# A change to a kernel

A Trainium2 kernel in raw Bass. Each change is traced through the code before it is run; then its result is given, and at the end why.

## The inputs

From the reference program:

~~~python
kernel_name = 'mk_gps_d2_gnn_r32_3c14df'
~~~

The reference program's inputs, by name, type and shape:

~~~text
x: float32 [3125, 256]
src: int32 [50000]
dst: int32 [50000]
L0_gnn_W: float32 [256, 256]
L0_gnn_att_src: float32 [256]
L0_gnn_att_dst: float32 [256]
L0_gnn_bias: float32 [256]
L0_gnn_W_ih: float32 [1024, 256]
L0_gnn_W_hh: float32 [1024, 256]
L0_mix_w_qkv: float32 [256, 768]
L0_mix_b_qkv: float32 [768]
L0_mix_kln_g: float32 [32]
L0_mix_kln_b: float32 [32]
L0_mix_vln_g: float32 [32]
L0_mix_vln_b: float32 [32]
L0_mix_w1: float32 [256, 256]
L0_mix_b1: float32 [256]
L0_mix_w2: float32 [256, 256]
L0_mix_b2: float32 [256]
L0_ffn_gate_w: float32 [256, 8]
L0_ffn_gate_b: float32 [8]
L0_ffn_W1: float32 [8, 256, 512]
L0_ffn_b1: float32 [8, 512]
L0_ffn_W2: float32 [8, 512, 256]
L0_ffn_b2: float32 [8, 256]
L1_gnn_W: float32 [256, 256]
L1_gnn_attn_l: float32 [8, 32]
L1_gnn_attn_r: float32 [8, 32]
L1_mix_Wqkv: float32 [256, 768]
L1_mix_Wproj: float32 [256, 256]
L1_mix_bproj: float32 [256]
L1_mix_ln_g: float32 [256]
L1_mix_ln_b: float32 [256]
L1_mix_Wg1: float32 [256, 64]
L1_mix_bg1: float32 [64]
L1_mix_Wg2: float32 [64, 256]
L1_mix_bg2: float32 [256]
L1_ffn_Wg: float32 [256, 8]
L1_ffn_bg: float32 [8]
L1_ffn_W1: float32 [8, 256, 512]
L1_ffn_b1: float32 [8, 512]
L1_ffn_W2: float32 [8, 512, 256]
L1_ffn_b2: float32 [8, 256]
~~~

## The kernel

This version passes the check below. Parts that the changes do not touch are left out, as marked.

~~~python
from contextlib import ExitStack
import concourse.bass as bass
from concourse import mybir
F32 = mybir.dt.float32
I32 = mybir.dt.int32
ALU = mybir.AluOpType
ACT = mybir.ActivationFunctionType
AX = mybir.AxisListType
MAX = bass.bass_isa.ReduceOp.max
N, E = 3125, 50000
P, NT = 125, 25
D = 256
KD = D // 128
HEADS, HC = 8, 32
NE, HID = 8, 512
KH = HID // 128
EPS = 1e-5
SLOPE = 0.2
# ... lines 19 to 23 left out
WIN = 2
GE = WIN * 128
NG = (E + NT * (GE - 1)) // GE + 1
# ... lines 27 to 33 left out
        self.eng, self.sem, self.per = eng, sem, per
# ... lines 35 to 47 left out
    def sem(self, name):
        self.sems.append(self.nc.alloc_semaphore(name))
        return self.sems[-1]
# ... lines 51 to 61 left out
def valid(t):
    return not isinstance(t, int) or 0 <= t < NT
def pipelined(eng, body, lag, slots=2):
# ... lines 65 to 75 left out
def row_of(t3, t):
    return t3[:, bass.ds(t, 1), :].rearrange("p a d -> p (a d)")
# ... lines 78 to 105 left out
def edge_tables(nc, m, src, dst, x, jobs):
    with Stage(nc) as c:
        def sb(n, s, d=F32):
            return c.enter_context(nc.sbuf_tensor(n, s, d))
        def sem(n):
            return c.sem(n)
# ... lines 112 to 131 left out
        loaded, chain, counted, summed = sem("edge_loaded"), sem("edge_chain"), sem("edge_counted"), sem("edge_summed")
        joined, stored, setup, tabled, turned = sem("edge_joined"), sem("edge_stored"), sem("edge_setup"), sem("edge_tabled"), sem("edge_turned")
# ... lines 134 to 136 left out
        with nc.Block() as block:
# ... lines 138 to 212 left out
            def _(pe):
# ... lines 214 to 217 left out
                for h in range(2):
                    for x in range(2):
                        at = (h * 2 + x) * 128
# ... lines 221 to 223 left out
def order_edges(nc, m, c, unordered, pairs, dstf, first):
    def sb(n, s, d=F32):
        return c.enter_context(nc.sbuf_tensor("order_" + n, s, d))
# ... lines 227 to 234 left out
    low_set, chain, owned, ranked, placed, moved, gone, go = [
        c.sem("order_" + n) for n in ("low_set", "chain", "owned", "ranked", "placed", "moved", "gone", "go")]
    def flags(eng):
        _, r = nc.values_load_multi_w_load_instructions(unordered[0:1, 0:2], engines=[eng.engine], min_val=0, max_val=P)
# ... lines 239 to 308 left out
    def sb(n, s):
        return c.enter_context(nc.sbuf_tensor(n, s, F32))
# ... lines 311 to 352 left out
def weights0_turned(nc, m):
    wn, an, gn = m.wn, m.an, m.gn
    with Stage(nc) as c2:
        mean = c2.enter_context(nc.sbuf_tensor("w0_mean", [128, 2 * HEADS], F32))
        turned, kept, chain = [c2.sem("w0_" + n) for n in ("turned", "kept", "chain")]
        with nc.Block() as block:
            @block.tensor
            def _(pe):
# ... lines 361 to 367 left out
                for k in range(KD):
                    for u in range(6):
                        at = 2 + 2 * k + u // 4
# ... lines 371 to 388 left out
def load_edges(nc, m, eng, edges_in, lo, hi):
    S = len(edges_in)
    def load(b, first):
        _, e0 = nc.values_load_multi_w_load_instructions(m.gtab[0:1, 1, bass.ds(b * S, S)], engines=[eng.engine],
                                                         min_val=0, max_val=E)
# ... lines 394 to 403 left out
def edge_columns(nc, m):
    with Stage(nc) as c, nc.sbuf_tensor("edge_tiles", [1, NG], F32) as tiles, nc.Block() as block:
        copied, spread, chain = c.sem("edge_tiles_copied"), c.sem("edge_tiles_spread"), c.sem("edge_local_chain")
# ... lines 407 to 420 left out
class GateHidden:
    def __init__(self, nc, m, c):
        def sb(n, s):
            return c.enter_context(nc.sbuf_tensor("gate_" + n, s, F32))
# ... lines 425 to 428 left out
        (self.chain, self.varred, self.powered, self.rows3, self.turned, self.scaled, self.made, self.bent) = [
            c.sem("gate_" + n) for n in ("chain", "varred", "powered", "rows3", "turned", "scaled", "made", "bent")]
# ... lines 431 to 442 left out
    def vector(self, v, t, s):
        m = self.m
        if valid(t):
            wait_count(v, self.turned, t - 1)
            v.tensor_scalar(self.x3[:, s, :], row_of(m.xs, t), self.scale3[:, bass.ds(t, 1)], self.shift3[:, bass.ds(t, 1)],
                            ALU.mult, ALU.add).then_inc(self.rows3, 1)
        if valid(t - 1):
            v.wait_ge(self.turned, t)
# ... lines 451 to 455 left out
    def tensor(self, pe, t, s):
        m = self.m
        if valid(t):
# ... lines 459 to 462 left out
            ins.then_inc(self.turned, 1)
# ... lines 464 to 474 left out
def node_tables(nc, m, tag, H, with_gate=False, edge_part=None):
    W = D + 2 * H
    C = 5
    with Stage(nc) as c:
        def sb(n, s):
            return c.enter_context(nc.sbuf_tensor(tag + n, s, F32))
        def sem(n):
            return c.sem(tag + n)
# ... lines 483 to 485 left out
        chain, normed, added, turned, staged, rowed, row_kept, ones_set, stored = [
            sem(n) for n in ("_chain", "_normed", "_added", "_turned", "_staged", "_rowed", "_row_kept", "_ones_set", "_stored")]
        edges_in = [sem(f"_edges_in{s}") for s in range(8)] if edge_part else []
        gate = GateHidden(nc, m, c) if with_gate else None
        with nc.Block() as block:
# ... lines 491 to 495 left out
            def _(v):
                if with_gate:
                    gate.vector_start(v)
                v.scalar_tensor_tensor(shift[:, :], m.mean[:, :], -1.0, m.rstd[:, :], ALU.mult, ALU.mult).then_inc(chain, 1)
                v.wait_ge(chain, 1)
                if H == 1:
                    v.memset(m.acc[:, :, D + 1:D + 2], 1.0).then_inc(ones_set, 1)
                def body(t, s):
                    if valid(t):
                        wait_count(v, turned, t - 1)
                        v.tensor_scalar(xn[:, s, :], row_of(m.xs, t), m.rstd[:, bass.ds(t, 1)], shift[:, bass.ds(t, 1)],
                                        ALU.mult, ALU.add).then_inc(normed, 1)
                    if valid(t - 3):
                        v.wait_ge(rowed, t - 2)
                        v.tensor_copy(row_of(m.adm[:, :, 0:H], t - 3), m.bank[3 - s][0:P, D + H:W])
                        v.tensor_copy(row_of(m.acc[:, :, 0:D + H], t - 3), m.bank[3 - s][0:P, 0:D + H]).then_inc(row_kept, 1)
                    if valid(t) and not with_gate:
                        v.wait_ge(normed, t + 1)
                        x_t = row_of(m.xs, t)
                        v.tensor_tensor(x_t, x_t, xn[:, s, :], ALU.add).then_inc(added, 1)
# ... lines 516 to 519 left out
            def _(a):
                def body(t, s):
                    if valid(t):
                        a.wait_ge(turned, t + 1)
                        wait_count(a, rowed, t - 1)
                        a.activation(xst[:, s, :, :], by_feature(m.bank[s]), ACT.Copy)
                        a.activation(m.xT[:, :, tile_cols(t)], by_feature(m.bank[s]), ACT.Copy).then_inc(staged, 1)
                    if with_gate:
                        gate.scalar(a, t, s)
                pipelined(a, body, 3 if with_gate else 0)
            @block.tensor
            def _(pe):
                def body(t, s):
                    if valid(t):
                        pe.wait_ge(normed, t + 1)
                        wait_count(pe, staged, t - 1)
                        for k in range(KD):
                            ins = pe.transpose(m.bank[s][:, k * 128:k * 128 + P], xn[:, s, k * 128:(k + 1) * 128], m.ident[0:P, 0:P])
                        ins.then_inc(turned, 1)
                    if valid(t - 2):
                        pe.wait_ge(staged, t - 1)
# ... lines 541 to 548 left out
            def _(sp):
# ... lines 550 to 553 left out
                for i in range(0, NT, C):
                    sp.wait_ge(row_kept, i + C)
                    sp.dma_start(m.table[H].rearrange("(t p) w -> p t w", p=P)[:, i:i + C, :],
                                 m.acc[:, i:i + C, 0:table_width(H)]).then_inc(stored, 16)
                sp.wait_ge(stored, 16 * (NT // C))
def score_bounds(nc, m, tag, H):
    with Stage(nc) as c:
        def sb(n, s, d=F32):
            return c.enter_context(nc.sbuf_tensor(tag + n, s, d))
        def sem(n):
            return c.sem(tag + n)
# ... lines 565 to 571 left out
        chain, ended, maxed, zed, exped = [sem(n) for n in ("_chain", "_ended", "_maxed", "_zed", "_exped")]
# ... lines 573 to 596 left out
        with nc.Block() as block:
            @block.vector
            def _(v):
                if H == 1:
                    k = Chain(v, zed, 0)
                    k.link(v.tensor_tensor(z[:, :, :], asrc, adm_a, ALU.add))
                    k.link(v.tensor_scalar(es[:, :, :], z[:, :, :], SLOPE, None, ALU.mult))
                    k.link(v.tensor_tensor(z[:, :, :], z[:, :, :], es[:, :, :], ALU.max))
                    v.tensor_tensor(z[:, :, :], z[:, :, :], adm_m, ALU.subtract).then_inc(zed, 1)
                    v.wait_ge(exped, 1)
                    with v.Fori(0, NT // 5) as b:
                        for u in range(5):
                            row = row_of(m.acc[:, :, 0:D + 2], b * 5 + u)
                            v.tensor_scalar(row, row, row_of(es, b * 5 + u), None, ALU.mult)
                else:
                    v.memset(m.acc[:, :, :], 0.0)
            @block.scalar
            def _(a):
                if H == 1:
                    a.wait_ge(zed, 4)
                    a.activation(es[:, :, :], z[:, :, :], ACT.Exp).then_inc(exped, 1)
def own_maxima(nc, m, c, tag, H, far):
    def sb(n, s, d=F32):
        return c.enter_context(nc.sbuf_tensor(tag + "_own" + n, s, d))
    def sem(n):
        return c.sem(tag + "_own" + n)
    idx = sb("_idx", [128, WIN], I32)
    rows = sb("_rows", [128, WIN, table_width(H)])
    one = sb("_one", [128, WIN, P])
    push = sb("_push", [P, WIN * 128])
    wide = sb("_wide", [128, WIN, P])
    cand = sb("_cand", [P, WIN * 128])
# ... lines 629 to 631 left out
    chain, hot, turned, fetched, widened, spread, bound, go = [
        sem(n) for n in ("_chain", "_hot", "_turned", "_fetched", "_widened", "_spread", "_bound", "_go")]
    adm_a, adm_m = m.adm[:, :, 0:H], m.adm[:, :, H:2 * H]
    def flag(eng):
        _, r = nc.values_load_multi_w_load_instructions(far[0:1, 0:1], engines=[eng.engine], min_val=0, max_val=1)
        return r[0]
    with nc.Block() as block:
        @block.gpsimd
        def _(pool):
            with pool.If(flag(pool) > 0):
                with pool.Fori(0, NG) as g:
                    pool.wait_ge(hot, g + 1)
                    pool.sem_inc(go, 1)
                    for w in range(WIN):
                        pool.indirect_dma_start(rows[:, w, :], None, m.table[H],
                                                bass.IndirectOffsetOnAxis(ap=idx[:, w:w + 1], axis=0)).then_inc(fetched, 16)
        @block.tensor
        def _(pe):
            with pe.If(flag(pe) > 0):
                with pe.Fori(0, NG) as g:
                    pe.wait_ge(hot, g + 1)
                    for w in range(WIN):
                        ins = pe.transpose(m.bank[0][0:P, w * 128:(w + 1) * 128], one[:, w, :], m.ident[:, :])
                    ins.then_inc(turned, 1)
                    for h in range(H):
                        pe.wait_ge(widened, g * H + (h + 1))
                        for w in range(WIN):
                            ins = pe.matmul(m.bank[1][0:P, w * 128:(w + 1) * 128], wide[:, w, :], m.ident[:, :], start=True, stop=True)
                        ins.then_inc(spread, 1)
        @block.vector
        def _(v):
            with v.If(flag(v) > 0):
                k = Chain(v, chain, 1)
                k.step(0)
                if H == 1:
                    k.link(v.tensor_copy(best[:, :, :], m.acc[:, :, D:D + 1]))
                else:
                    k.link(v.memset(best[:, :, :], -FLOOR))
                k = Chain(v, chain, 1 + WIN + 1 + H * (WIN + 3))
                with v.Fori(0, NG) as g:
                    k.step(g)
                    k.base = k.base + 1
                    _, tile = nc.values_load_multi_w_load_instructions(m.gtab[0:1, 0, bass.ds(g, 1)], engines=[v.engine],
                                                                       min_val=0, max_val=NT - 1)
                    k.link(v.tensor_copy(idx[:, :], m.eall[:, bass.ds(g * 4, 4)].rearrange("p (w x) -> p w x", x=2)[:, :, 0]))
                    for w in range(WIN):
                        k.link(v.tensor_scalar(one[:, w, :], m.count[:, :], m.local[:, bass.ds(g * WIN + w, 1)], None, ALU.is_equal))
                    v.sem_inc(hot, 1)
                    v.wait_ge(turned, g + 1)
                    k.link(v.tensor_scalar(push[:, :], m.bank[0][0:P, 0:WIN * 128], -1.0, FLOOR, ALU.add, ALU.mult))
                    v.wait_ge(fetched, g * (16 * WIN) + 16 * WIN)
                    for h in range(H):
                        for w in range(WIN):
                            k.link(v.tensor_scalar(wide[:, w, :], m.ones[:, 0:P], rows[:, w, D + h:D + h + 1], None, ALU.mult))
                        v.sem_inc(widened, 1)
                        v.wait_ge(spread, g * H + (h + 1))
                        k.link(v.tensor_tensor(cand[:, :], m.bank[1][0:P, 0:WIN * 128], push[:, :], ALU.add))
                        k.link(v.tensor_reduce(top[:, :], cand[:, :], AX.X, ALU.max))
                        mine = row_of(best[:, :, h:h + 1], tile[0])
                        k.link(v.tensor_tensor(mine, mine, top[:, :], ALU.max))
                    k.close()
                k = Chain(v, bound, 3)
                k.link(v.tensor_tensor(adm_m, adm_a, best[:, :, :], ALU.add))
# ... lines 695 to 713 stand in the diff
            wts = sb("_wts", [128, 2, PW, 1])
            won = sb("_won", [128, 2, PW, P])
        else:
            msg = sb("_msg", [128, 2, PW, D + H])
# ... lines 718 to 869 stand in the diff
        def sb(n, s):
            return c.enter_context(nc.sbuf_tensor("cell_" + n, s, F32))
        def sem(n):
            return c.sem("cell_" + n)
        rden = sb("rden", [P, NT])
        hb = sb("hb", [P, 2, D])
        hbT = sb("hbT", [128, 2, KD, P])
        gio = sb("gio", [P, 2, 2 * D])
        gg = sb("gg", [P, 2, D])
        cc = sb("cc", [P, 2, D])
        tc = sb("tc", [P, 2, D])
        inv, agged, tanhed, turned, kept, gated, acted = sem("inv"), sem("agged"), sem("tanhed"), sem("turned"), sem("kept"), sem("gated"), sem("acted")
        celled, ctanhed, hid, addd = sem("celled"), sem("ctanhed"), sem("hid"), sem("addd")
        with nc.Block() as block:
            @block.vector
            def _(v):
                v.reciprocal(rden[:, :], m.acc[:, :, D + 1]).then_inc(inv, 1)
                v.wait_ge(inv, 1)
                def body(t, s):
                    if valid(t - 5):
                        v.wait_ge(ctanhed, t - 4)
                        v.tensor_tensor(cc[:, 1 - s, :], gio[:, 1 - s, D:2 * D], tc[:, 1 - s, :], ALU.mult).then_inc(hid, 1)
                    if valid(t):
                        wait_count(v, turned, t - 1)
                        v.scalar_tensor_tensor(hb[:, s, :], row_of(m.acc[:, :, 0:D], t), rden[:, bass.ds(t, 1)], m.gbias[:, :],
                                               ALU.mult, ALU.add).then_inc(agged, 1)
                    if valid(t - 5):
                        v.wait_ge(hid, t - 4)
                        x = row_of(m.xs, t - 5)
                        v.tensor_tensor(x, x, cc[:, 1 - s, :], ALU.add).then_inc(addd, 1)
                    if valid(t - 6):
                        wait_count(v, addd, t - 5)
                        v.bn_stats(row_of(m.stats, t - 6), row_of(m.xs, t - 6))
                    if valid(t - 3):
                        v.wait_ge(acted, t - 2)
                        wait_count(v, addd, t - 4)
# ... lines 906 to 908 left out
            def _(a):
                def body(t, s):
# ... lines 911 to 918 left out
                    if valid(t - 1):
                        a.wait_ge(turned, t)
                        wait_count(a, gated, t - 2)
                        a.activation(hbT[:, 1 - s, :, :], by_feature(m.bank[1 - s]), ACT.Copy).then_inc(kept, 1)
# ... lines 923 to 927 left out
            def _(pe):
                def body(t, s):
                    if valid(t - 1):
                        pe.wait_ge(tanhed, t)
                        wait_count(pe, kept, t - 2)
                        for k in range(KD):
                            ins = pe.transpose(m.bank[1 - s][:, k * 128:k * 128 + P], hb[:, 1 - s, k * 128:(k + 1) * 128], m.ident[0:P, 0:P])
                        ins.then_inc(turned, 1)
                    if valid(t - 2):
                        pe.wait_ge(kept, t - 1)
# ... lines 938 to 944 left out
def mix0_keys(nc, m):
    G = 2 * HEADS
    with Stage(nc) as c:
        def sb(n, s):
            return c.enter_context(nc.sbuf_tensor("keys_" + n, s, F32))
        def sem(n):
            return c.sem("keys_" + n)
# ... lines 952 to 957 left out
        xstaged, made, biased, squared, reduced, varred, powered, normed, summed, zeroed = [
            sem(n) for n in ("staged", "made", "biased", "squared", "reduced", "varred", "powered", "normed", "summed", "zeroed")]
        norm_chain, kept = sem("norm_chain"), sem("kept")
        edges_in = [sem(f"edges_in{s}") for s in range(8)]
        with nc.Block() as block:
# ... lines 963 to 966 left out
            def _(a):
                def body(t, s):
                    if valid(t):
                        wait_count(a, made, t - 1)
                        a.activation(xst[:, s % 2, :, :], m.xT[:, :, tile_cols(t)], ACT.Copy).then_inc(xstaged, 1)
                    if valid(t - 1):
                        a.wait_ge(biased, t)
                        wait_count(a, reduced, t - 2)
                        a.activation(sq[:, (s - 1) % 2, :], kv[:, (s - 1) % 4, :], ACT.Square).then_inc(squared, 1)
                pipelined(a, body, 1, 4)
            @block.tensor
            def _(pe):
                pe.wait_ge(zeroed, 1)
                pe.matmul(m.bank[2][:, 0:D], zeros[:, :], zeros[:, :].unsqueeze(1).to_broadcast([P, KD, 128]), start=True, stop=False)
                def body(t, s):
                    if valid(t):
                        pe.wait_ge(xstaged, t + 1)
                        wait_count(pe, biased, t - 1)
                        for k in range(KD):
                            ins = pe.matmul(m.bank[s % 2][0:P, :], xst[:, s % 2, k, :], m.wkv[:, k, :], start=(k == 0), stop=(k == KD - 1))
                        ins.then_inc(made, 1)
                    if valid(t - 4):
                        o = s
                        pe.wait_ge(normed, t - 3)
                        for k in range(KD):
                            ins = pe.matmul(m.bank[2][:, k * 128:(k + 1) * 128], kv[:, o, k * 128:(k + 1) * 128],
                                            kv[:, o, D + k * 128:D + (k + 1) * 128], start=False, stop=False, skip_group_check=True)
                        ins.then_inc(summed, 1)
                pipelined(pe, body, 4, 4)
                pe.matmul(m.bank[2][:, 0:D], zeros[:, :], zeros[:, :].unsqueeze(1).to_broadcast([P, KD, 128]),
                          start=False, stop=True).then_inc(summed, 1)
            @block.gpsimd
            def _(pool):
                def body(t, s):
                    pool.wait_ge(varred, t + 1)
                    wait_count(pool, norm_chain, (t - 2) * 2 + 1)
                    pool.tensor_tensor(rs[:, s, :], var[:, s, :], m.half[0:P, 0:G], ALU.pow).then_inc(powered, 1)
                pipelined(pool, body, 0)
            @block.vector
            def _(v):
# ... lines 1007 to 1009 left out
                def body(t, s):
# ... lines 1011 to 1015 left out
                    if valid(t - 3):
                        v.wait_ge(powered, t - 2)
                        v.tensor_tensor(grouped(kv[:, o3, :]), grouped(kv[:, o3, :]),
                                        rs[:, o3 % 2, :].unsqueeze(2).to_broadcast([P, G, HC]), ALU.mult).then_inc(norm_chain, 1)
# ... lines 1020 to 1025 left out
                    if valid(t):
                        v.wait_ge(made, t + 1)
                        wait_count(v, summed, t - 3)
# ... lines 1029 to 1033 left out
                v.wait_ge(summed, NT + 1)
                v.tensor_scalar(m.kv[:, :, :].rearrange("p k n -> p (k n)"), m.bank[2][:, 0:D], 1.0 / N, None, ALU.mult).then_inc(kept, 1)
                v.wait_ge(kept, 1)
                v.tensor_tensor(m.kv[:, :, :], m.kv[:, :, :], m.headmask[:, :].unsqueeze(1).to_broadcast([128, KD, 128]), ALU.mult)
def mix0_queries(nc, m):
    with Stage(nc) as c:
        def sb(n, s):
            return c.enter_context(nc.sbuf_tensor("query_" + n, s, F32))
        def sem(n):
            return c.sem("query_" + n)
# ... lines 1044 to 1047 left out
        with nc.Block() as block:
# ... lines 1049 to 1077 left out
            def _(a):
                def body(t, s):
                    if valid(t):
                        a.wait_ge(queried, t + 1)
                        wait_count(a, mixed, t - 1)
                        for k in range(KD):
                            ins = a.activation(qT[:, s, k, :], m.bank[s][:, k * 128:k * 128 + P], ACT.Identity, bias=m.bq[:, k:k + 1])
                        ins.then_inc(qkept, 1)
                    if valid(t - 2):
                        a.wait_ge(hidden, t - 1)
                        a.activation(m.xT[:, :, tile_cols(t - 2)], by_feature(m.bank[4 + s]), ACT.Copy).then_inc(hkept, 1)
# ... lines 1089 to 1091 left out
                def body(t, s):
                    v.wait_ge(mixed, t + 1)
                    wait_count(v, hidden, t - 1)
                    v.tensor_tensor(ret[:, s, :, :], by_feature(m.bank[2 + s]), m.xT[:, :, tile_cols(t)], ALU.add).then_inc(returned, 1)
                pipelined(v, body, 0)
def mix0_out(nc, m):
    with Stage(nc) as c:
        def sb(n, s):
            return c.enter_context(nc.sbuf_tensor("mixout_" + n, s, F32))
        def sem(n):
            return c.sem("mixout_" + n)
        hT = sb("hT", [128, 2, KD, P])
        bent, made, biased, added = [sem(n) for n in ("bent", "made", "biased", "added")]
        edges_in = [sem(f"edges_in{s}") for s in range(8)]
        with nc.Block() as block:
# ... lines 1107 to 1111 left out
                def body(t, s):
                    wait_count(a, made, t - 1)
                    for k in range(KD):
                        ins = a.activation(hT[:, s, k, :], m.xT[:, k, tile_cols(t)], ACT.Gelu, bias=m.b1[:, k:k + 1])
                    ins.then_inc(bent, 1)
                pipelined(a, body, 0)
            @block.tensor
            def _(pe):
                def body(t, s):
                    pe.wait_ge(bent, t + 1)
                    wait_count(pe, added, t - 1)
                    for k in range(KD):
                        ins = pe.matmul(m.bank[s][0:P, 0:D], hT[:, s, k, :], m.w2[:, k, :], start=(k == 0), stop=(k == KD - 1))
                    ins.then_inc(made, 1)
# ... lines 1126 to 1128 left out
                def body(t, s):
                    x = row_of(m.xs, t)
                    v.tensor_tensor(x, x, m.b2[:, :], ALU.add).then_inc(biased, 1)
                    v.wait_ge(biased, t + 1)
                    v.wait_ge(made, t + 1)
                    v.tensor_tensor(x, x, m.bank[s][0:P, 0:D], ALU.add).then_inc(added, 1)
                pipelined(v, body, 0)
def experts(nc, m, tag, gw, gb, W1, b1, W2, b2, weighted, jobs, out):
    B, C = 5, 5
# ... lines 1138 to 1140 left out
    with Stage(nc) as c:
        def sb(n, s, d=F32):
            return c.enter_context(nc.sbuf_tensor(tag + n, s, d))
        def sem(n):
            return c.sem(tag + n)
# ... lines 1146 to 1156 left out
        one = [sb(f"_one{i}", [P, NT, NE]) for i in range(2)]
        both = sb("_both", [P, NT, NE])
# ... lines 1159 to 1165 left out
        count = sb("_count", [128, NE])
# ... lines 1167 to 1200 left out
        def halves(u, x):
            at = (u % 2 * 2 + x) * C
# ... lines 1203 to 1205 left out
        chain, numbered, normed, turned, staged, logged, kept = [
            sem(n) for n in ("_chain", "_numbered", "_normed", "_turned", "_staged", "_logged", "_kept")]
        masked, ranked, tabled, hot, hot_read, inverted, indexed, chosen, exped = [
# ... lines 1209 to 1214 left out
        flipped, flat, hidden, bent, made, summed, halved, used = [
# ... lines 1216 to 1223 left out
        with nc.Block() as block:
# ... lines 1225 to 1293 left out
            def _(pe):
# ... lines 1295 to 1297 left out
                def turn(t):
                    pe.wait_ge(normed, t + 1)
                    if t >= 2:
                        pe.wait_ge(staged, t - 1)
                    for k in range(KD):
                        ins = pe.transpose(m.bank[t % 2][:, k * 128:k * 128 + P], m.acc[:, t, k * 128:(k + 1) * 128], m.ident[0:P, 0:P])
                    ins.then_inc(turned, 1)
# ... lines 1305 to 1311 left out
                def rank(i):
                    pe.wait_ge(masked, i + 1)
                    at = both[:, i * B:(i + 1) * B, :].rearrange("p t e -> p (t e)")
# ... lines 1315 to 1392 left out
            def _(v):
# ... lines 1394 to 1399 left out
                def keep(t):
                    v.wait_ge(logged, t + 1)
                    v.tensor_tensor(row_of(lg, t), m.bank[2 + t % 2][0:P, 0:NE], gbs[:, :], ALU.add).then_inc(kept, 1)
# ... lines 1403 to 1467 left out
                for g in range(NC // C):
                    s = g % 2
                    at = slice(g * C, (g + 1) * C)
# ... lines 1471 to 1530 left out
    def sb(n, s):
        return c.enter_context(nc.sbuf_tensor(n, s, F32))
# ... lines 1533 to 1557 left out
def score_columns1(nc, m):
    al = m.al
    with Stage(nc) as c2:
        pr = c2.enter_context(nc.sbuf_tensor("w1_prod", [128, KD, 2, D], F32))
        chain = c2.sem("w1_chain")
        with nc.Block() as block:
            @block.vector
            def _(v):
                k = Chain(v, chain, 0)
                for b in range(KD):
                    for x in range(2):
                        k.link(v.tensor_tensor(pr[:, b, x, :], m.nodew[:, b, 0:D], al[:, x, :], ALU.mult))
                        at = D + x * HEADS
                        k.link(v.tensor_reduce(m.nodew[:, b, at:at + HEADS], pr[:, b, x, :].rearrange("p (h c) -> p h c", c=HC), AX.X, ALU.add))
def mix1_keys(nc, m):
    C = 5
    with Stage(nc) as c:
        def sb(n, s):
            return c.enter_context(nc.sbuf_tensor("keys1_" + n, s, F32))
        def sem(n):
            return c.sem("keys1_" + n)
        rden = sb("rden", [P, NT, HEADS])
        neg = sb("neg", [P, 2, C, D])
        made, kept, topped, chain, lowered, exped = [sem(n) for n in ("made", "kept", "topped", "chain", "lowered", "exped")]
# ... lines 1582 to 1584 left out
                def body(t, s):
                    wait_count(pe, kept, t - 4)
                    for o in range(KD):
                        for k in range(KD):
                            ins = pe.matmul(m.bank[s][:, o * 128:o * 128 + P], m.wqkv[:, k, D + o * 128:D + (o + 1) * 128],
                                            m.xT[:, k, tile_cols(t)], start=(k == 0), stop=(k == KD - 1))
                    ins.then_inc(made, 1)
# ... lines 1592 to 1622 left out
def mix1_context(nc, m):
    with Stage(nc) as c:
        def sb(n, s):
            return c.enter_context(nc.sbuf_tensor("ctx_" + n, s, F32))
        def sem(n):
            return c.sem("ctx_" + n)
# ... lines 1629 to 1635 left out
        staged, exped, turned, made, ekept, vkept, summed, zeroed, chain = [
            sem(n) for n in ("staged", "exped", "turned", "made", "ekept", "vkept", "summed", "zeroed", "chain")]
        bias_chain, added = sem("bias_chain"), sem("added")
# ... lines 1639 to 1641 left out
                def body(t, s):
                    wait_count(a, turned, t - 1)
                    for k in range(KD):
                        ins = a.activation(ekT[:, s, k, :], m.kT[:, k, tile_cols(t)], ACT.Exp, bias=m.nmax[:, k:k + 1],
                                           accum_out=part[:, k, bass.ds(t, 1)])
                    ins.then_inc(exped, 1)
                    wait_count(a, made, t - 1)
                    a.activation(xst[:, s, :, :], m.xT[:, :, tile_cols(t)], ACT.Copy).then_inc(staged, 1)
# ... lines 1650 to 1678 left out
                def body(t, s):
                    x = row_of(m.xs, t)
                    v.scalar_tensor_tensor(x, x, -1.0, m.bproj[:, :], ALU.add, ALU.add).then_inc(bias_chain, 1)
                    v.wait_ge(turned, t + 1)
                    wait_count(v, summed, t - 1)
                    v.tensor_copy(ek[:, s, :], m.bank[s][0:P, 0:D]).then_inc(ekept, 1)
                    v.wait_ge(made, t + 1)
                    v.tensor_copy(vv[:, s, :], m.bank[2 + s][0:P, 0:D]).then_inc(vkept, 1)
                    v.wait_ge(bias_chain, t + 1)
                    x = row_of(m.xs, t)
                    v.tensor_tensor(x, x, row_of(m.acc[:, :, 0:D], t), ALU.add).then_inc(added, 1)
# ... lines 1690 to 1698 left out
def mix1_out(nc, m):
    with Stage(nc) as c:
        def sb(n, s):
            return c.enter_context(nc.sbuf_tensor("out1_" + n, s, F32))
        def sem(n):
            return c.sem("out1_" + n)
# ... lines 1705 to 1707 left out
        queried, qkept, mixed, gated, opened, gone, made, added = [
# ... lines 1709 to 1740 left out
                def body(t, s):
                    a.wait_ge(queried, t + 1)
                    wait_count(a, mixed, t - 1)
                    a.activation(qT[:, s, :, :], by_feature(m.bank[s]), ACT.Copy).then_inc(qkept, 1)
                    a.wait_ge(gated, t + 1)
                    wait_count(a, gone, t - 1)
                    for k in range(KD):
                        ins = a.activation(eg[:, s, k, :], m.bank[6][:, k * 128:k * 128 + P], ACT.Sigmoid, bias=m.bg2[:, k:k + 1])
                    ins.then_inc(opened, 1)
# ... lines 1750 to 1752 left out
                def body(t, s):
                    if valid(t):
                        v.wait_ge(opened, t + 1)
                        v.wait_ge(mixed, t + 1)
                        wait_count(v, made, t - 1)
                        v.tensor_tensor(goT[:, s, :, :], by_feature(m.bank[2 + s]), eg[:, s, :, :], ALU.mult).then_inc(gone, 1)
                    if valid(t - 1):
                        x = row_of(m.xs, t - 1)
                        v.wait_ge(made, t)
                        v.tensor_tensor(x, x, m.bank[5 - s][0:P, 0:D], ALU.add).then_inc(added, 1)
                    if valid(t - 2):
                        v.wait_ge(added, t - 1)
                        v.bn_stats(row_of(m.stats, t - 2), row_of(m.xs, t - 2))
                pipelined(v, body, 2)
def program(nc, w, out):
    m = Memory()
    m.edges = nc.dram_tensor("edge_list", [E + PAD, 2], I32).ap()
    m.table = {H: nc.dram_tensor(f"table{H}", [N, table_width(H)], F32).ap() for H in (1, HEADS)}
# ... lines 1771 to 1774 left out
        def sb(n, s, d=F32):
            return c.enter_context(nc.sbuf_tensor(n, s, d))
        m.bank = [c.enter_context(nc.psum_tensor(f"bank{i}", [128, 512], F32)) for i in range(8)]
        m.ident = sb("ident", [128, 128])
        m.ones = sb("ones", [128, 128])
        m.before = sb("before", [P, P])
        m.headmask = sb("headmask", [128, 128])
        m.count = sb("count", [128, P])
        m.local = sb("local", [128, NG * WIN])
# ... lines 1784 to 1786 left out
        m.acc = sb("acc", [P, NT, D + HEADS])
        m.adm = sb("adm", [P, NT, 2 * HEADS])
# ... lines 1789 to 1793 left out
        m.gtab = sb("gtab", [1, 2, NG], I32)
# ... lines 1795 to 1797 left out
        m.eall = sb("eall", [128, NG * 4], I32)
# ... lines 1799 to 1849 left out
~~~

## The check

Each version is built for the chip and then run in the instruction-level simulator with its race detector on. The run must end, and the outputs must be finite and agree with the reference within bounds. A version can fail by a data race, a semaphore race, a deadlock, NaN or inf, wrong values, a read of memory that it has not written, or a refusal by the build. The simulator fills memory that was never written with NaN and refuses most reads of bytes that still belong to an earlier tile.

## Change 1, to the kernel above

~~~diff
--- before.py
+++ after.py
@@ -695,19 +695,18 @@
                 k.link(v.tensor_scalar(low[:, :, :], adm_m, SLOPE, None, ALU.mult))
                 k.link(v.tensor_tensor(adm_m, adm_m, low[:, :, :], ALU.max))
 def edge_sums(nc, m, tag, H):
-    T, R = 8, 8
+    R, O = 8, 4
     W = table_width(H)
     PW = 2 * WIN
     NP = NG // 2
-    NR = NP // T
+    LOAD = 4
     with Stage(nc) as c:
         def sb(n, s, d=F32):
             return c.enter_context(nc.sbuf_tensor(tag + n, s, d))
         def sem(n):
             return c.sem(tag + n)
-        idx = sb("_idx", [128, R, PW], I32)
         rows = sb("_rows", [128, R, PW, W])
-        one = sb("_one", [128, T, PW, P])
+        one = sb("_one", [128, O, PW, P])
         oneT = sb("_oneT", [P, 2, PW * 128])
         stage = sb("_stage", [P, 4, 2, 2 * H])
         if H == 1:
@@ -718,152 +717,148 @@
         z = sb("_z", [128, 2, PW, H])
         y = sb("_y", [128, 2, PW, H])
         gathered = [sem(f"_gathered{r}") for r in range(R)]
-        staged, turned, kept, scored, zed, exped = sem("_staged"), sem("_turned"), sem("_kept"), sem("_scored"), sem("_zed"), sem("_exped")
-        numbered = sem("_numbered")
-        msged, summed, added, chain, go = sem("_msged"), sem("_summed"), sem("_added"), sem("_chain"), sem("_go")
+        marked, turned, kept, scored, zchain, zed, exped, weighed, summed, added = [
+            sem(n) for n in ("_marked", "_turned", "_kept", "_scored", "_zchain", "_zed", "_exped", "_weighed", "_summed", "_added")]
         turn_banks = (m.bank[0], m.bank[7])
         sum_banks = [m.bank[2:4], m.bank[4:6]]
         scores_of = [m.bank[i][:, 0:PW * 2 * H].rearrange("p (w x) -> p w x", w=PW) for i in (1, 6)]
         def valid(q):
-            return not isinstance(q, int) or 0 <= q < NP
-        def wait(eng, sem, value):
-            if not isinstance(value, int) or value > 0:
-                eng.wait_ge(sem, value)
-        def rounds(eng, body):
-            for u in range(T):
-                body(0, u)
-            with eng.Fori(1, NR - 1) as b:
-                for u in range(T):
-                    body(b, u)
-            for u in range(T):
-                body(NR - 1, u)
-            for u in range(4):
-                body(NR, u)
-        def tiles_of(eng, g, n):
-            _, tiles = nc.values_load_multi_w_load_instructions(m.gtab[0:1, 0, bass.ds(g, n)], engines=[eng.engine],
-                                                                min_val=0, max_val=NT - 1)
-            return tiles
+            return 0 <= q < NP
+        def tiles_of(eng):
+            held = []
+            def of(q):
+                if q % LOAD == 0:
+                    _, held[:] = nc.values_load_multi_w_load_instructions(
+                        m.gtab[0:1, 0, q * 2:(q + LOAD) * 2], engines=[eng.engine], min_val=0, max_val=NT - 1,
+                        skip_runtime_bounds_check_because="the table's entries are cut to the last tile")
+                return held[q % LOAD * 2:q % LOAD * 2 + 2]
+            return of
         with nc.Block() as block:
             @block.gpsimd
             def _(pool):
-                def body(b, r):
-                    q = b * T + r
-                    pool.wait_ge(numbered, q + 1)
-                    wait(pool, summed if H == 1 else msged, q - (R - 1))
-                    pool.sem_inc(go, 1)
+                for q in range(NP):
+                    if q >= R:
+                        pool.wait_ge(summed if H == 1 else weighed, q - R + 1)
                     for w in range(PW):
-                        pool.indirect_dma_start(rows[:, r % R, w, :], None, m.table[H],
-                                                bass.IndirectOffsetOnAxis(ap=idx[:, r % R, w:w + 1], axis=0)).then_inc(gathered[r % R], 16)
-                for r in range(T):
-                    body(0, r)
-                with pool.Fori(1, NR) as b:
-                    for r in range(T):
-                        body(b, r)
+                        at = (q * PW + w) * 2
+                        pool.indirect_dma_start(rows[:, q % R, w, :], None, m.table[H],
+                                                bass.IndirectOffsetOnAxis(ap=m.eall[:, at:at + 1], axis=0)).then_inc(gathered[q % R], 16)
             @block.tensor
             def _(pe):
-                def body(b, u):
-                    q = b * T + u
-                    if valid(q):
-                        pe.wait_ge(staged, q + 1)
-                        wait(pe, kept, q - 1)
-                        for w in range(PW):
-                            ins = pe.transpose(turn_banks[u % 2][0:P, w * 128:(w + 1) * 128], one[:, u, w, :], m.ident[:, :])
-                        ins.then_inc(turned, 1)
-                    if valid(q - 1):
-                        u1 = (u - 1) % T
-                        pe.wait_ge(kept, q)
-                        wait(pe, zed, q - 2)
-                        for w in range(PW):
-                            ins = pe.matmul(scores_of[u1 % 2][:, w, :], oneT[:, u1 % 2, w * 128:(w + 1) * 128],
-                                            stage[:, u1 % 4, w // WIN, :], start=True, stop=True)
-                        ins.then_inc(scored, 1)
-                    q3, u3 = q - 3, (u - 3) % T
-                    if valid(q3):
-                        pe.wait_ge(msged, q3 + 1)
-                        wait(pe, added, q3 * 2 - 2)
-                        for w in range(PW):
-                            left, right = (won[:, u3 % 2, w, :], rows[:, u3 % R, w, :]) if H == 1 else (one[:, u3, w, :], msg[:, u3 % 2, w, :])
-                            ins = pe.matmul(sum_banks[u3 % 2][w // WIN][0:P, 0:W], left, right,
-                                            start=(w % WIN == 0), stop=(w % WIN == WIN - 1))
-                        ins.then_inc(summed, 1)
-                rounds(pe, body)
+                def keep_going(n):
+                    for _ in range(n):
+                        pe.matmul(m.bank[1][:, 128:256], m.ident[:, :], m.ident[:, :], start=True, stop=True)
+                def sums(q):
+                    pe.wait_ge(weighed, q + 1)
+                    if q >= 2:
+                        pe.wait_ge(added, 2 * q - 2)
+                    for w in range(PW):
+                        left, right = (won[:, q % 2, w, :], rows[:, q % R, w, :]) if H == 1 else (one[:, q % O, w, :], msg[:, q % 2, w, :])
+                        ins = pe.matmul(sum_banks[q % 2][w // WIN][0:P, 0:W], left, right,
+                                        start=(w % WIN == 0), stop=(w % WIN == WIN - 1))
+                    ins.then_inc(summed, 1)
+                def scores(q):
+                    pe.wait_ge(kept, q + 1)
+                    if q >= 2:
+                        pe.wait_ge(zed, q - 1)
+                    for w in range(PW):
+                        ins = pe.matmul(scores_of[q % 2][:, w, :], oneT[:, q % 2, w * 128:(w + 1) * 128],
+                                        stage[:, q % 4, w // WIN, :], start=True, stop=True)
+                    ins.then_inc(scored, 1)
+                def turn(q):
+                    pe.wait_ge(marked, q + 1)
+                    if q >= 2:
+                        pe.wait_ge(kept, q - 1)
+                    for w in range(PW):
+                        ins = pe.transpose(turn_banks[q % 2][0:P, w * 128:(w + 1) * 128], one[:, q % O, w, :], m.ident[:, :])
+                    ins.then_inc(turned, 1)
+                for i in range(NP + 3):
+                    keep_going(2)
+                    if valid(i - 3):
+                        sums(i - 3)
+                    keep_going(2)
+                    if valid(i - 1):
+                        scores(i - 1)
+                    keep_going(2)
+                    if valid(i):
+                        turn(i)
             @block.scalar
             def _(a):
-                def body(b, u):
-                    q = b * T + u
-                    q3, u3 = q - 3, (u - 3) % T
-                    if valid(q3):
-                        a.wait_ge(zed, q3 + 1)
-                        a.activation(wts[:, u3 % 2, :, :] if H == 1 else msg[:, u3 % 2, :, D:D + H], z[:, u3 % 2, :, :],
-                                     ACT.Exp).then_inc(exped, 1)
-                    if valid(q):
-                        tiles = tiles_of(a, q * 2, 2)
-                        wait(a, scored, q - 1)
-                        for i in range(2):
-                            a.activation(stage[:, u % 4, i, :], row_of(m.adm[:, :, 0:2 * H], tiles[i]), ACT.Copy)
-                        a.wait_ge(turned, q + 1)
-                        a.activation(oneT[:, u % 2, :], turn_banks[u % 2][0:P, 0:PW * 128], ACT.Copy).then_inc(kept, 1)
-                rounds(a, body)
+                tiles_at = tiles_of(a)
+                def expose(q):
+                    a.wait_ge(zed, q + 1)
+                    if H == 1:
+                        if q >= 2:
+                            a.wait_ge(weighed, q - 1)
+                        a.activation(wts[:, q % 2, :, :], z[:, q % 2, :, :], ACT.Exp).then_inc(exped, 1)
+                    else:
+                        if q >= 2:
+                            a.wait_ge(summed, q - 1)
+                        a.activation(msg[:, q % 2, :, D:D + H], z[:, q % 2, :, :], ACT.Exp).then_inc(exped, 1)
+                def keep(q):
+                    tiles = tiles_at(q)
+                    if q >= 4:
+                        a.wait_ge(scored, q - 3)
+                    for i in range(2):
+                        a.activation(stage[:, q % 4, i, :], row_of(m.adm[:, :, 0:2 * H], tiles[i]), ACT.Copy)
+                    a.wait_ge(turned, q + 1)
+                    if q >= 2:
+                        a.wait_ge(scored, q - 1)
+                    a.activation(oneT[:, q % 2, :], turn_banks[q % 2][0:P, 0:PW * 128], ACT.Copy).then_inc(kept, 1)
+                for i in range(NP + 2):
+                    if valid(i - 2):
+                        expose(i - 2)
+                    if valid(i):
+                        keep(i)
             @block.vector
             def _(v):
-                def number(q, u):
-                    v.tensor_copy(idx[:, u, :], m.eall[:, bass.ds(q * 8, 8)].rearrange("p (w x) -> p w x", x=2)[:, :, 0]).then_inc(numbered, 1)
-                def add(q, u, i):
-                    wait(v, added, q * 2 + i)
-                    acc = row_of(m.acc[:, :, 0:W], tiles[2 * (u % 4) + i])
-                    v.tensor_tensor(acc, acc, sum_banks[u % 2][i][0:P, 0:W], ALU.add).then_inc(added, 1)
-                for q in range(R - 3):
-                    number(q, q)
-                tiles = []
-                def body(b, u):
-                    q = b * T + u
-                    q3, u3 = q - 3, (u - 3) % T
-                    q4, q5 = q - 4, q - 5
-                    turn = q3 // R if isinstance(q3, int) else b * (T // R) + (u - 3) // R
-                    zq, yq = z[:, u3 % 2, :, :], y[:, u3 % 2, :, :]
-                    if valid(q3):
-                        v.wait_ge(scored, q3 + 1)
-                        v.wait_ge(gathered[u3 % R], turn * (16 * PW) + 16 * PW)
-                    if valid(q5):
-                        v.wait_ge(summed, q5 + 1)
-                    for w in range(PW):
-                        if valid(q3) and w == 0:
-                            v.tensor_tensor(zq, rows[:, u3 % R, :, D:D + H], scores_of[u3 % 2][:, :, 0:H], ALU.add).then_inc(chain, 1)
-                        if valid(q3) and w == 1:
-                            v.wait_ge(chain, q3 * 3 + 1)
-                            v.scalar_tensor_tensor(yq, zq, SLOPE, zq, ALU.mult, ALU.max).then_inc(chain, 1)
-                        if valid(q3) and w == 2:
-                            v.wait_ge(chain, q3 * 3 + 2)
-                            v.tensor_tensor(zq, yq, scores_of[u3 % 2][:, :, H:2 * H], ALU.subtract).then_inc(chain, 1)
-                        if valid(q3) and w == 3:
-                            v.wait_ge(chain, q3 * 3 + 3)
-                            v.tensor_scalar(zq, zq, 0.0, None, ALU.min).then_inc(zed, 1)
-                        if valid(q):
-                            ins = v.tensor_scalar(one[:, u, w, :], m.count[:, :], m.local[:, bass.ds(q * PW + w, 1)], None, ALU.is_equal)
-                            if w == PW - 1:
-                                ins.then_inc(staged, 1)
-                    if valid(q + R - 3):
-                        number(q + R - 3, u3 % R)
-                    if valid(q3) and H == 1:
-                        v.wait_ge(exped, q3 + 1)
-                        for w in range(PW):
-                            ins = v.tensor_scalar(won[:, u3 % 2, w, :], m.count[:, :], m.local[:, bass.ds(q3 * PW + w, 1)],
-                                                  wts[:, u3 % 2, w, :], ALU.is_equal, ALU.mult)
-                        ins.then_inc(msged, 1)
-                    if valid(q3) and H > 1:
-                        v.wait_ge(exped, q3 + 1)
-                        for w in range(PW):
-                            ins = v.tensor_tensor(msg[:, u3 % 2, w, 0:D].rearrange("p (h x) -> p h x", h=H),
-                                                  rows[:, u3 % R, w, 0:D].rearrange("p (h x) -> p h x", h=H),
-                                                  msg[:, u3 % 2, w, D:D + H].unsqueeze(2).to_broadcast([128, H, D // H]), ALU.mult)
-                        ins.then_inc(msged, 1)
+                tiles_at = tiles_of(v)
+                def add(q, i, tile):
+                    if 2 * q + i > 0:
+                        v.wait_ge(added, 2 * q + i)
+                    acc = row_of(m.acc[:, :, 0:W], tile)
+                    v.tensor_tensor(acc, acc, sum_banks[q % 2][i][0:P, 0:W], ALU.add).then_inc(added, 1)
+                def mark(q):
+                    there = m.local[:, q * PW:(q + 1) * PW].unsqueeze(2).to_broadcast([128, PW, P])
+                    v.tensor_tensor(one[:, q % O, :, :], m.count[:, :].unsqueeze(1).to_broadcast([128, PW, P]), there,
+                                    ALU.is_equal).then_inc(marked, 1)
+                def weigh(q):
+                    v.wait_ge(exped, q + 1)
+                    if H == 1:
+                        if q >= 2:
+                            v.wait_ge(summed, q - 1)
+                        v.tensor_tensor(won[:, q % 2, :, :], one[:, q % O, :, :], wts[:, q % 2, :, :].to_broadcast([128, PW, P]),
+                                        ALU.mult).then_inc(weighed, 1)
+                    else:
+                        v.tensor_tensor(msg[:, q % 2, :, 0:D].rearrange("p w (h x) -> p w h x", h=H),
+                                        rows[:, q % R, :, 0:D].rearrange("p w (h x) -> p w h x", h=H),
+                                        msg[:, q % 2, :, D:D + H].unsqueeze(3).to_broadcast([128, PW, H, D // H]),
+                                        ALU.mult).then_inc(weighed, 1)
+                for i in range(NP + 4):
+                    q, q2, q4 = i, i - 2, i - 4
+                    zq, yq = z[:, q2 % 2, :, :], y[:, q2 % 2, :, :]
+                    got = scores_of[q2 % 2]
                     if valid(q4):
-                        if u % 4 == 0:
-                            tiles[:] = tiles_of(v, q4 * 2, 8)
+                        tiles = tiles_at(q4)
                         v.wait_ge(summed, q4 + 1)
-                        add(q4, u, 0)
-                        add(q4, u, 1)
-                rounds(v, body)
+                        add(q4, 0, tiles[0])
+                    if valid(q2):
+                        v.wait_ge(gathered[q2 % R], (q2 // R + 1) * (16 * PW))
+                        v.wait_ge(scored, q2 + 1)
+                        v.tensor_tensor(zq, rows[:, q2 % R, :, D:D + H], got[:, :, 0:H], ALU.add).then_inc(zchain, 1)
+                    if valid(q4):
+                        add(q4, 1, tiles[1])
+                    if valid(q2):
+                        v.wait_ge(zchain, 3 * q2 + 1)
+                        v.scalar_tensor_tensor(yq, zq, SLOPE, zq, ALU.mult, ALU.max).then_inc(zchain, 1)
+                        v.wait_ge(zchain, 3 * q2 + 2)
+                        v.tensor_tensor(zq, yq, got[:, :, H:2 * H], ALU.subtract).then_inc(zchain, 1)
+                        v.wait_ge(zchain, 3 * q2 + 3)
+                        v.tensor_scalar(zq, zq, 0.0, None, ALU.min).then_inc(zed, 1)
+                    if valid(q):
+                        mark(q)
+                    if valid(q2):
+                        weigh(q2)
                 v.wait_ge(added, 2 * NP)
 def graph_attention0(nc, m):
     with Stage(nc) as c:
~~~

### Trace

1. The diff, all inside `edge_sums`.
- Hunk 1: `T` and `NR` go, `O = 4` and `LOAD = 4` arrive; `idx` is removed; `one` shrinks from 8 slots to 4.
- Hunk 2, semaphores: `staged`, `msged`, `chain` become `marked`, `weighed`, `zchain`; `numbered` and `go` go. `rounds` and `Fori` give way to Python loops; `tiles_of` loads 8 entries of `m.gtab` per four steps.
- Pool: the gather takes offsets from `m.eall[:, at:at + 1]`.
- PE: `keep_going` writes `m.bank[1][:, 128:256]` six times per trip; `sums`, `scores`, `turn` keep lags 3, 1, 0.
- ACT: `expose` moves to lag 2; new waits on `weighed`, `summed`, `scored`.
- DVE: z chain and `weigh` at lag 2, `add` at lag 4, `mark` is one `tensor_tensor`.

2. Constants. `GE` = 256. `NG` = (50000 + 25·255) // 256 + 1 = 56375 // 256 + 1 = 221. `NP` = 110, `PW` = 4. The old code had `NR` = 110 // 8 = 13, so 104 steps, yet ended on `v.wait_ge(added, 2 * NP)` = 220 while producing only 208 adds if only 13 rounds ran. Its round `NR` ran `u` = 0..3, q = 104..107, still valid for 110, giving adds up to q4 = 103: 208. That wait could never be met, so the passing code cannot have run with `NP` = 110. Lines 27 to 33 are left out; the passing code is consistent only with `NP` a multiple of 8 (112, `NG` = 224). With that, the last load `q*2:(q+LOAD)*2` at q = 108 is 216:224, inside `NG` = 224. The trace continues with `NP` = 112.

3. Pool. `at` = (q·4 + w)·2 = 8q + 2w, the same columns the old `number` copied (`x` = 0). Last: 8·111 + 6 = 894 < 896. `m.eall` is I32 and written in an earlier stage. Slot q % 8 of `rows` is rewritten after `summed` or `weighed` ≥ q − 7, step q − 8 done. For H = 1 `summed` follows `weighed`, `exped`, `zed`, hence the DVE read of `rows`. Slot reuse is ordered, and `gathered[r]` has one batch in flight, so the wait for 64·(q2 // 8 + 1) is unambiguous.

4. Bank 1. `scores_of` uses banks 1 and 6, columns 0 to 8H (at most 64). Even q scores land in bank 1. `keep_going` writes columns 128:256 of the same bank, all 128 partitions, `start=True`, and carries no wait and no increment. Data is disjoint, and scores matmuls are single `start=True, stop=True` groups, so cleared bits do no harm to values. The question is whether TensorE writes bank 1 while DVE reads it.

5. Run q = 0. PE trip 1: `scores(0)` writes bank 1, `scored` = 1; then `keep_going(2)`, then `turn(1)`; trip 2 opens with `keep_going(2)`, `keep_going(2)`, then `scores(1)` waits `kept` ≥ 2. DVE trip 2: `v.wait_ge(scored, q2 + 1)` passes at 1, then reads `got[:, :, 0:H]` from bank 1, and later `got[:, :, H:2 * H]`. The two `keep_going` matmuls directly behind `scores(0)` are ordered neither before this read (no increment after them that DVE waits on; DVE waits only `gathered` and `scored` ≥ 1) nor after it (PE first waits on `zed` in `scores(2)`, `zed` ≥ 1, trip 3, or indirectly `weighed` ≥ 1 in `sums(0)`). So eight filler matmuls between `scores(0)` and `sums(0)` are unordered with the DVE reads of bank 1. The Trainium skill, "PSUM — Partial Sum Buffer", states that a TensorE write and a VectorE read of one bank and quadrant at once collide even at disjoint columns, and that PSUM must be guarded by bank, not address. Both accesses cover all four quadrants. The same recurs for every even q: at q = 56 the fillers after `scores(56)` run free of DVE trip 58; at q = 110 likewise. This is a bank conflict.

6. Reuse of `one` with 4 slots. `mark(q)` at DVE trip q overwrites slot of q − 4. Readers: `turn(q−4)`, `sums(q−4)` for H = 8, `weigh(q−4)` for H = 1. Trip q begins with `v.wait_ge(summed, q4 + 1)`, so `sums(q−4)` is complete, which followed `weighed` ≥ q − 3 and, by matmul program order, `turn(q−4)`. All three close. `weigh(q2)` reads `one` written by `mark(q2)` on the same engine; the chain `marked`, `turned`, `kept`, `scored`, `zed`, `exped` orders it.

7. `z` and `y`. The first write of `zq` at trip q2 + 2 must follow ACT's read in `expose(q2−2)`: `weigh(q2−2)` waited `exped` ≥ q2 − 1 earlier on DVE. The earlier DVE accesses to that slot finished before `zed`, hence before `exped`. `zchain` gains 3 per step; waits 3q2 + 1..3 match the just-issued instruction.

8. ACT. `wts` slot q % 2 waits `weighed` ≥ q − 1; `msg` waits `summed` ≥ q − 1, both step q − 2. The DVE write of `msg[..., 0:D]` follows `exped`, so inherits `summed`. `won` waits `summed` ≥ q − 1 itself. `stage` slot q % 4 waits `scored` ≥ q − 3; `oneT` waits `scored` ≥ q − 1. `kept` rides on the `oneT` copy behind the `stage` copies, on a FIFO queue. Turn banks 0 and 7 wait `kept` ≥ q − 1. These hold.

9. Sum banks. `sums(q)` waits `added` ≥ 2q − 2, both adds of q − 2. `add` waits for the previous add. Final count 224 = 2·`NP`.

10. Deadlock. DVE trip i needs `summed` ≥ i − 3, PE trip i − 1, which needs `weighed` from DVE trip i − 2 and adds from trip i − 2. It needs `scored` ≥ i − 1, PE trip i − 1, needing `kept` ≥ i − 1 from ACT trip i − 2, whose `expose(i−4)` needs `zed` from DVE trip i − 2 and `summed` ≥ i − 5. DVE `weigh(i−2)` needs ACT trip i's `expose(i−2)`; ACT trip i − 1's `keep(i−1)` needs `turn(i−1)`, PE trip i − 1, needing `mark(i−1)`. For H = 8, `expose(i−2)` needs `summed` ≥ i − 3, already met. No cycle.

11. Build. The new `tensor_tensor` operands are SBUF, start at partition 0, with at most three free dims. SBUF shrinks. Each engine now makes 28 static loads of 8 values, with a new keyword `skip_runtime_bounds_check_because`; whether the builder accepts it and frees registers, the Trainium skill does not say.

12. Weighing. No printed line shows a refusal, deadlock or wrong value. The one fault is the unguarded `keep_going` write into bank 1 against the DVE reads of `scores_of[0]`, unordered from q = 0 and on every even step. The forecast is a PSUM bank conflict reported as a data race; a pass would need the detector to judge by bytes alone.

Verdict before the run: it fails with a data race (chance of passing: 30 in 100).

### Result

The version failed with a data race.

~~~text
PsumBankConflict: PSUM bank conflict (core 0): DVE READ(bank1) and the earlier PE WRITE(bank1) both use PSUM bank 1, partitions 0-31, and nothing orders them: the earlier instruction is PE instruction #557 and engine DVE is only synchronized with PE instructions through #547.
Prior Instruction I-5056 :  PE Matmult out=[dt.float32@bank1_set+128:[[512, 128], [1, 128]]] in=[dt.float32@ident_set:[[128, 128], [1, 128]], dt.float32@ident_set:[[128, 128], [1, 128]]] start_tensor_calc=True stop_tensor_calc=True tile_size=(128, 128) tile_position=(0, 0) 
Current Instruction I-10554 : DVE TensorTensor wait:S[es0_scored]>=1 out=[dt.float32@es0_z_set:[[8, 128], [1, 4]]] in=[dt.float32@es0_rows_set+256:[[8256, 128], [258, 4]], dt.float32@bank1_set:[[512, 128], [2, 4]]] op=AluOpType.add  update:S[es0_zchain]++1
~~~

## Trying a fix

Step 5 found this fault. I-5056 is a `keep_going` matmul at `bank1_set+128`; I-10554 is trip 2's z add, waiting `es0_scored` ≥ 1. That wait covers PE through #547. Two fillers, four transposes and four fillers later comes #557, if waits carry no numbers.

~~~diff
--- before.py
+++ after.py
@@ -748,5 +748,5 @@
                 def keep_going(n):
                     for _ in range(n):
-                        pe.matmul(m.bank[1][:, 128:256], m.ident[:, :], m.ident[:, :], start=True, stop=True)
+                        pe.matmul(turn_banks[i % 2][:, 128:256], m.ident[:, :], m.ident[:, :], start=True, stop=True)
                 def sums(q):
                     pe.wait_ge(weighed, q + 1)
~~~

Trip `i` fills the bank `turn(i)` will overwrite. ACT last read it in `keep(i - 2)`; `scores(i - 2)`, one trip earlier, already waited `kept` ≥ i - 1. ACT reads it next after `turned` ≥ i + 1, behind every filler. The transposes rewrite all 512 columns of the rows read. The last fillers rely on the block's end, as other unsignalled instructions do. No count or space changes; a fault hidden later in the run remains the main risk. Chance of passing: 85 in 100.

The patched version passed the check.

The pass confirms that fillers in `turn_banks[i % 2]` stay clear of ACT's reads, and that no second fault lay behind the first; the patched version was not run on a chip. The patch cures the fault with no new wait: the `kept` wait in `scores(i - 2)` puts the fillers after ACT's last read, and ACT's wait on `turned` puts its next read after them. It gives up neither the six fillers a trip nor the two turn banks. No other printed line calls for the same repair.

## Why change 1 failed

The deciding rule is in the message and in the Trainium skill, "PSUM — Partial Sum Buffer": two engines must be ordered per bank and quadrant, whatever the columns. In the kernel before the change, the only writes to bank 1 in `edge_sums` were the score matmuls, fenced by `scored` and `zed`.

A chip would be harmed whenever the two accesses overlap in time: that page reports a collision error and, for most colliding reads, wrong data (not run).

The trace in hindsight. The forecast was right. Steps 4 and 5 decided it and named the reported pair.

Step 5 has one false detail. "PE first waits on `zed` in `scores(2)`": the first order after the reads is `pe.wait_ge(marked, q + 1)` in `turn(2)`, since `mark(2)` follows `zchain` ≥ 3. Its count of eight unordered fillers is right, though not for the reason it gives: ten lie between `scores(0)` and `sums(0)`, and the two after `turn(2)` are ordered.

Step 2's `NP` = 112 was inferred around left-out lines; the counts in steps 3, 5, 9 and 11 rest on it, and neither the message nor the pass prints it. Step 11's "Each engine" is too wide: only ACT and DVE call `tiles_of`. The first run settles step 11's doubt, since the build accepted the loads, and step 12's, since the detector judges by bank. The patched version passed with the slot reuse of steps 6 to 8 unchanged.

To carry over. When a change adds filler matmuls with no semaphores, list every VectorE and ScalarE access, read or write, to the PSUM bank and quadrants they target, not only to their columns. Each such access needs an order against the fillers, before or after it. Waits already in the code may give that order for another bank, or for the filler at another place in TensorE's program; otherwise a new wait can give it, or the filler can take a bank or quadrant that the other engines leave alone.
